# A change to a kernel

A Trainium2 kernel in raw Bass. Each change is traced through the code before it is run; then its result is given, and at the end why.

## The inputs

From the reference program:

~~~python
kernel_name = 'mk_macaron_d1_jaxref_r8_67ffb7'
~~~

The reference program's inputs, by name, type and shape:

~~~text
L0_attn_x: float32 [8, 256, 128]
L0_attn_W_in: float32 [128, 512]
L0_attn_conv_w: float32 [256, 1, 4]
L0_attn_conv_b: float32 [256]
L0_attn_A_log: float32 [16]
L0_attn_D: float32 [256]
L0_attn_W_x: float32 [256, 96]
L0_attn_W_dt: float32 [64, 256]
L0_attn_b_dt: float32 [256]
L0_attn_W_out: float32 [256, 128]
L0_ffn_ln1_g: float32 [128]
L0_ffn_ln1_b: float32 [128]
L0_ffn_attn_w: float32 [128, 128]
L0_ffn_ln2_g: float32 [128]
L0_ffn_ln2_b: float32 [128]
L0_ffn_gate_w: float32 [8, 128]
L0_ffn_gate_proj: float32 [8, 512, 128]
L0_ffn_up_proj: float32 [8, 512, 128]
L0_ffn_down_proj: float32 [8, 128, 512]
~~~

## The kernel

This version passes the check below. Parts that the changes do not touch are left out, as marked.

~~~python
from contextlib import ExitStack
import concourse.bass as bass
from concourse import mybir
ALU = mybir.AluOpType
ACT = mybir.ActivationFunctionType
F32 = mybir.dt.float32
BF16 = mybir.dt.bfloat16
U32 = mybir.dt.uint32
P = 128
D = 128
NT = 16
GT = 4
NG = NT // GT
GW = GT * P
NE = 8
FI = 512
NI = FI // P
DI = 256
NH = DI // P
NB = 8
L = 256
GB = GW // L
NS = 16
# ... lines 24 to 30 stand in the diff
    with ctx:
        def sb(name, shape, dt=F32):
            return ctx.enter_context(nc.sbuf_tensor(name, shape, dt))
        def sem(name):
            return ctx.enter_context(nc.semaphore(name))
        bank = ctx.enter_context(nc.psum_tensor("bank", [P, 8, 512], F32))
        x = sb("x", [P, NT, D])
        normed = sb("normed", [P, NT, D])
        x0 = sb("x0", [P, NT, D])
        hid = sb("hid", [P, NT, D])
        aT = sb("aT", [P, NT * P])
        tT = sb("tT", [P, NT * P])
        gate_w = sb("gate_w", [P, NE, FI])
        up_w = sb("up_w", [P, NE, FI])
        down_w = sb("down_w", [P, NE, NI, D])
        attn_w = sb("attn_w", [P, D])
        router_w = sb("router_w", [P, NE])
        ln_cols = sb("ln_cols", [P, 4])
        ident = sb("ident", [P, P])
        iota8 = sb("iota8", [P, NE])
        eps = sb("eps", [P, 1])
        stats = sb("stats", [P, NT, 6])
        mv = sb("mv", [P, NT, 2])
        std = sb("std", [P, NT])
        rstd = sb("rstd", [P, NT])
        logits = sb("logits", [P, NT, NE])
        top = sb("top", [P, NT, 8])
        topi = sb("topi", [P, NT, 8], U32)
        topf = sb("topf", [P, NT, 2])
# ... lines 60 to 68 stand in the diff
        w_in = sb("w_in", [P, 2 * DI])
        conv_w = sb("conv_w", [P, NH, KC])
        cols = sb("cols", [P, 3, NH])
        w_dtlr = sb("w_dtlr", [P, NH, DR])
        w_bc = sb("w_bc", [P, NH, 3 * 2 * NS])
        w_dt = sb("w_dt", [DR, DI])
        w_out = sb("w_out", [P, NH, D])
        a_col = sb("a_col", [P, NS])
        u_raw = sb("u_raw", [P, NH, NB, L + KC - 1])
        dt = u_raw[:].rearrange("p h b l -> p (h b l)")[:, 0:NH * NB * L].rearrange("p (h b l) -> p h b l", h=NH, b=NB)
# ... lines 79 to 85 stand in the diff
        sel = sb("sel", [96, 2 * NS, P], BF16)
        sp_relu, sp_tmp = sg, act
        sp_exp = aT[:, 0:2 * GW].rearrange("p (s n) -> p s n", s=2)
        sp_ln = aT[:, 2 * GW:4 * GW].rearrange("p (s n) -> p s n", s=2)
        yg = aT[:, 0:NH * GW].rearrange("p (s n) -> p s n", s=NH)
        def scan_buffer(t):
            return t[:].rearrange("p a b -> p (a b)").rearrange("p (s n) -> p s n", s=2)
        decay = scan_buffer(normed)
# ... lines 94 to 99 stand in the diff
        dve_step = sem("dve_step"); act_step = sem("act_step")
        var_ready = sem("var_ready"); std_ready = sem("std_ready"); normed_ready = sem("normed_ready")
# ... lines 102 to 116 stand in the diff
        block = ctx.enter_context(nc.Block())
        LN_RUNS = 2 + 2 + 1 + 2
        FFN_LN = [[0, 1, 2], [4, 5, 6]]
        MAMBA_LN = 3
        TURN = {1: 0, 2: 1, 3: 2, 5: 3, 6: 4}
        @block.sync
        def _(sp):
            sp.dma_start(x[:], a["x"].rearrange("(t p) d -> p t d", p=P)).then_inc(x_in, 16)
            sp.dma_start(ln_cols[:], a["ln_cols"]).then_inc(small_in, 16)
            sp.dma_start(attn_w[:], a["attn_w"]).then_inc(small_in, 16)
            sp.dma_start(router_w[:], a["router_w"]).then_inc(small_in, 16)
            sp.dma_start(gate_w[:], a["gate_w"]).then_inc(big_in, 16)
            sp.dma_start(up_w[:], a["up_w"]).then_inc(big_in, 16)
            sp.dma_start(down_w[:], a["down_w"]).then_inc(big_in, 16)
            sp.dma_start(w_in[:], a["w_in"]).then_inc(mamba_in, 16)
            sp.dma_start(conv_w[:], a["conv_w"]).then_inc(mamba_in, 16)
            sp.dma_start(cols[:], a["cols"]).then_inc(mamba_in, 16)
            sp.dma_start(w_dtlr[:], a["w_dtlr"]).then_inc(mamba_in, 16)
            sp.dma_start(w_bc[:], a["w_bc"]).then_inc(mamba_in, 16)
# ... lines 136 to 145 stand in the diff
            g.memset(ident[:], 0.0).then_inc(pool_step, 1)
            g.memset(sel[:], 0.0).then_inc(pool_step, 1)
# ... lines 148 to 154 stand in the diff
                ins = g.affine_select(out=sel[:], in_=sel[:], compare_op=ALU.not_equal, fill=1.0, base=-32 * part,
# ... lines 156 to 181 stand in the diff
                e, l, r, t = sp_exp[:, s, :], sp_ln[:, s, :], sp_relu[:, s, :], sp_tmp[:, s, :]
                d = dt[:, h, GB * gq:GB * (gq + 1), :].rearrange("p b l -> p (b l)")
                uq = u[:, h, GB * gq:GB * (gq + 1), :].rearrange("p b l -> p (b l)")
                pool.wait_ge(sp_ready, q + 1)
                for ins in (lambda: g.tensor_scalar(t, e, 1.0, 1.0, ALU.add, ALU.subtract),
                            lambda: g.tensor_tensor(t, e, t, ALU.subtract),
                            lambda: g.tensor_tensor(t, t, l, ALU.add),
                            lambda: g.tensor_tensor(d, t, r, ALU.add)):
                    ins().then_inc(pool_step, 1)
# ... lines 191 to 197 stand in the diff
            def std_of(k):
                eng.wait_ge(var_ready, k + 1)
                s.activation(std[:], mv[:, :, 1], ACT.Sqrt, bias=eps[:, 0:1]).then_inc(std_ready, 1)
            def turned_out(k, dst, scale, bias):
                for g in range(NG):
                    n = NG * TURN[k] + g
                    eng.wait_ge(turned, n + 1)
                    s.activation(dst[:, bass.ts(g, GW)], bank[:, n % 2, :], ACT.Identity, bias=bias, scale=scale)\
                        .then_inc(turned_used, 1)
            def ffn(r):
                base = STEPS * r
                std_of(FFN_LN[r][0])
                std_of(FFN_LN[r][1])
                turned_out(FFN_LN[r][1], aT, ln_cols[:, 0:1], ln_cols[:, 1:2])
                std_of(FFN_LN[r][2])
                turned_out(FFN_LN[r][2], tT, ln_cols[:, 2:3], ln_cols[:, 3:4])
                eng.wait_ge(gap_ready, r + 1)
                s.activation(ew[:], gap[:], ACT.Exp).then_inc(ew_ready, 1)
                def silu(n, p):
                    eng.wait_ge(gu_ready, n + 1)
                    eng.wait_ge(mul_done, n + 1)
                    s.activation(sg[:, p, :], bank[:, p, :], ACT.Silu).then_inc(silu_done, 1)
                def evac(n, p):
# ... lines 221 to 240 stand in the diff
            eng.wait_ge(mamba_in, MAMBA_LOADS)
            for g in range(NG):
                eng.wait_ge(uz_ready, g + 1)
                for h in range(NH):
                    s.activation(u_raw[:, h, GB * g:GB * (g + 1), KC - 1:],
                                 bank[:, 4 + h, :].rearrange("p (b l) -> p b l", l=L), ACT.Copy)
                    s.activation(u[:, h, GB * g:GB * (g + 1), :].rearrange("p b l -> p (b l)"), bank[:, 4 + h, :],
                                 ACT.Identity, bias=cols[:, 0, h:h + 1], scale=conv_w[:, h, KC - 1:KC])
                for h in range(NH):
                    ins = s.activation(zs[:, h, bass.ts(g, GW)], bank[:, 6 + h, :], ACT.Silu)
                ins.then_inc(uz_used, 1)
            for h in range(NH):
                eng.wait_ge(conv_done, h + 1)
                uh = u[:, h, :, :].rearrange("p b l -> p (b l)")
                s.activation(uh, uh, ACT.Silu).then_inc(u_ready, 1)
            s.activation(a_col[:], a_col[:], ACT.Exp).then_inc(act_step, 1)
            eng.wait_ge(act_step, 1)
            s.activation(a_col[:], a_col[:], ACT.Copy, scale=-1.0).then_inc(act_step, 1)
            for g in range(NG):
                eng.wait_ge(bcx_ready, g + 1)
                s.activation(dtlr[:, bass.ts(g, GW)], bank[0:DR, g % 2, :], ACT.Copy).then_inc(dtlr_ready, 1)
            for q in range(NG * NH):
                h = q % NH
                p = q % 2
                eng.wait_ge(dtx_ready, q + 1)
                if q >= 2:
                    eng.wait_ge(dt_ready, q - 1)
                x_in_bank = bank[:, 4 + q % 4, :]
                s.activation(sp_exp[:, p, :], x_in_bank, ACT.Abs, bias=cols[:, 2, h:h + 1]).then_inc(act_step, 1)
                s.activation(sp_relu[:, p, :], x_in_bank, ACT.Relu, bias=cols[:, 2, h:h + 1]).then_inc(dtx_used, 1)
                eng.wait_ge(act_step, 2 * q + 3)
                s.activation(sp_exp[:, p, :], sp_exp[:, p, :], ACT.Exp, scale=-1.0).then_inc(act_step, 1)
                eng.wait_ge(act_step, 2 * q + 4)
                s.activation(sp_ln[:, p, :], sp_exp[:, p, :], ACT.Ln, bias=1.0).then_inc(sp_ready, 1)
            eng.wait_ge(zero_ready, 1)
            eng.wait_ge(dt_ready, NG * NH)
            eng.sem_inc(decay_ready, AHEAD)
            decay_v = decay.rearrange("p s (h b l) -> p s h b l", h=NH, b=GB)
            with eng.Fori(0, NG) as c:
                for n in range(NS):
                    m = c * NS + n
                    eng.wait_ge(scan_done, m + 1)
                    eng.sem_inc(decay_begun, 1)
                    for h in range(NH):
                        ins = s.activation(decay_v[:, n % 2, h, :, 1:L], dt[:, h, bass.ts(c, GB), 1:L],
                                           ACT.Exp, scale=a_col[:, n:n + 1])
# ... lines 287 to 289 left out
        def _(pe):
            t = nc.tensor
            def turn_group(k, g):
                n = NG * TURN[k] + g
                pe.wait_ge(normed_ready, n + 1)
                if n >= 2:
                    pe.wait_ge(turned_used, n - 1)
                for i in range(GT):
                    ins = t.transpose(bank[:, n % 2, bass.ts(i, P)], normed[:, GT * g + i, :], ident[:])
                ins.then_inc(turned, 1)
            def ffn(r):
                base = STEPS * r
                k1, k2 = FFN_LN[r][1:]
                for g in range(NG):
                    turn_group(k1, g)
                    n = NG * r + g
                    pe.wait_ge(turned_used, NG * TURN[k1] + g + 1)
                    if n >= 2:
                        pe.wait_ge(attn_used, n - 1)
                    for i in range(GT):
                        ins = t.matmul(bank[:, 2 + g % 2, bass.ts(i, P)], aT[:, bass.ts(GT * g + i, P)], attn_w[:],
                                       start=True, stop=True)
                    ins.then_inc(attn_ready, 1)
                for g in range(NG):
                    turn_group(k2, g)
                    pe.wait_ge(turned_used, NG * TURN[k2] + g + 1)
                    for i in range(GT):
                        j = GT * g + i
# ... lines 318 to 370 stand in the diff
            ffn(0)
            for g in range(NG):
                turn_group(MAMBA_LN, g)
            pe.wait_ge(mamba_in, MAMBA_LOADS)
            for g in range(NG):
                pe.wait_ge(turned_used, NG * TURN[MAMBA_LN] + g + 1)
                if g == 0:
                    pe.wait_ge(x_ready, 1)
                else:
                    pe.wait_ge(uz_used, g)
                for q in range(2 * NH):
                    ins = t.matmul(bank[:, 4 + q, :], w_in[:, bass.ts(q, P)], aT[:, bass.ts(g, GW)], start=True, stop=True)
                ins.then_inc(uz_ready, 1)
            pe.wait_ge(u_ready, NH)
            for g in range(NG):
# ... lines 386 to 388 left out
                for h in range(NH):
                    t.matmul(bank[0:DR, g % 2, :], w_dtlr[:, h, :], u[:, h, GB * g:GB * (g + 1), :].rearrange("p b l -> p (b l)"),
                             start=(h == 0), stop=(h == NH - 1))
                for h in range(NH):
                    ins = t.matmul(bank[0:96, 2 + g % 2, :], w_bc[:, h, :], u[:, h, GB * g:GB * (g + 1), :].rearrange("p b l -> p (b l)"),
                                   start=(h == 0), stop=(h == NH - 1))
                ins.then_inc(bcx_ready, 1)
            pe.wait_ge(uz_used, NG)
            for q in range(NG * NH):
# ... lines 398 to 400 left out
                t.matmul(bank[:, 4 + q % 4, :], w_dt[:, bass.ts(q % NH, P)], dtlr[:, bass.ts(q // NH, GW)],
                         start=True, stop=True).then_inc(dtx_ready, 1)
            pe.wait_ge(bc_split, NG)
            pe.wait_ge(dtx_used, NG * NH)
            pe.sem_inc(bc_ready, AHEAD)
            pe.sem_inc(y_added, AHEAD)
            with pe.Fori(0, NG) as c:
                def spread(n):
                    m = c * NS + n
                    pe.wait_ge(read_done, m + 1)
                    t.matmul(bank[:, n % 2, :], sel[:, n, :], bc_hi[:, bass.ts(c, GW)], start=True, stop=True)
                    t.matmul(bank[:, 2 + n % 2, :], sel[:, NS + n, :], bc_hi[:, bass.ts(c, GW)], start=True, stop=True)\
# ... lines 413 to 415 left out
                for n in range(NS):
                    m = c * NS + n
                    pe.wait_ge(read_done, m + 1 + AHEAD)
                    if n == 0:
                        pe.wait_ge(y_used, c + 1)
                    for h in range(NH):
                        ins = t.matmul(bank[:, 4 + h, :], ident[:], read[:, n % 2, bass.ts(h, GW)],
# ... lines 423 to 427 left out
                for i in range(GT):
                    for h in range(NH):
                        ins = t.matmul(bank[:, 6, bass.ts(i, P)], yg[:, h, bass.ts(i, P)], w_out[:, h, :],
# ... lines 431 to 434 left out
        def _(dve):
            v = nc.vector
            count = [0]
            def settle(ins):
                count[0] += 1
                ins.then_inc(dve_step, 1)
                dve.wait_ge(dve_step, count[0])
            def layer_norm(k, src, dst):
                for j in range(NT):
                    ins = v.bn_stats(stats[:, j, :], src[:, j, :])
                settle(ins)
# ... lines 446 to 449 left out
                settle(v.reciprocal(rstd[:], std[:]))
                for j in range(NT):
                    ins = v.tensor_scalar(dst[:, j, :], src[:, j, :], mv[:, j, 0:1], rstd[:, j:j + 1],
                                          ALU.subtract, ALU.mult)
                    if k in TURN and j % GT == GT - 1:
                        ins.then_inc(normed_ready, 1)
                if k not in TURN:
                    settle(ins)
            def ffn(r):
                base = STEPS * r
                k0, k1, k2 = FFN_LN[r]
                layer_norm(k0, x, x0)
                layer_norm(k1, x0, normed)
                for g in range(NG):
                    dve.wait_ge(attn_ready, NG * r + g + 1)
                    ins = v.tensor_tensor(hid[:, GT * g:GT * (g + 1), :],
                                          bank[:, 2 + g % 2, :].rearrange("p (t d) -> p t d", d=D),
                                          x0[:, GT * g:GT * (g + 1), :], ALU.add)
                    ins.then_inc(attn_used, 1)
                dve.wait_ge(attn_used, NG * (r + 1))
                layer_norm(k2, hid, normed)
                dve.wait_ge(logits_ready, r + 1)
                settle(v.tensor_copy(logits[:].rearrange("p t e -> p (t e)"), bank[:, 7, 0:NT * NE]))
                for j in range(NT):
                    ins = v.max(top[:, j, :], logits[:, j, :])
                settle(ins)
                v.tensor_tensor(gap[:], top[:, :, 1], top[:, :, 0], ALU.subtract).then_inc(gap_ready, 1)
                for j in range(NT):
                    ins = v.max_index(topi[:, j, :], top[:, j, :], logits[:, j, :])
                settle(ins)
                settle(v.tensor_copy(topf[:], topi[:, :, 0:2]))
                dve.wait_ge(ew_ready, r + 1)
                settle(v.tensor_scalar(w[:, 1, :], ew[:], 1.0, None, ALU.add))
# ... lines 483 to 520 stand in the diff
            dve.wait_ge(uz_used, NG)
            for h in range(NH):
                for k in range(KC - 1):
                    ins = v.scalar_tensor_tensor(out=u[:, h, :, :], in0=u_raw[:, h, :, k:k + L], scalar=conv_w[:, h, k:k + 1],
                                                 in1=u[:, h, :, :], op0=ALU.mult, op1=ALU.add)
                    if k < KC - 2:
                        settle(ins)
                ins.then_inc(conv_done, 1)
            for g in range(NG):
                hi = bc_hi[:, bass.ts(g, GW)]
                src = bank[0:96, 2 + g % 2, :]
                dve.wait_ge(bcx_ready, g + 1)
                settle(v.tensor_copy(hi, src))
                settle(v.tensor_tensor(bc_r1, src, hi, ALU.subtract))
                settle(v.tensor_copy(bc_mid[:], bc_r1))
                settle(v.tensor_tensor(bc_r2, bc_r1, bc_mid[:], ALU.subtract))
                v.tensor_copy(hi[32:64, :], bc_mid[32:64, :])
                v.tensor_copy(hi[64:96, :], bc_r2[64:96, :]).then_inc(bc_split, 1)
            dve.wait_ge(dt_ready, NG * NH)
            dve.sem_inc(scan_done, AHEAD)
            dve.sem_inc(read_done, AHEAD)
            dve.sem_inc(y_used, 1)
            wide = [P, NH, GW]
            with dve.Fori(0, NG) as c:
                def drive_of(n):
                    m = c * NS + n
                    dve.wait_ge(bc_ready, m + 1 + AHEAD)
                    v.tensor_tensor(drive[:, n % 2, :].rearrange("p (h t) -> p h t", h=NH), dtu[:, :, bass.ts(c, GW)],
                                    bank[:, n % 2, :].unsqueeze(1).to_broadcast(wide), ALU.mult).then_inc(drive_done, 1)
                drive_of(0)
                for n in range(NS):
                    m = c * NS + n
                    dve.wait_ge(decay_ready, m + 1 + AHEAD)
                    dve.wait_ge(drive_done, m + 1)
                    v.tensor_tensor_scan(out=state[:, n % 2, :], data0=decay[:, n % 2, :], data1=drive[:, n % 2, :],
                                         initial=0.0, op0=ALU.mult, op1=ALU.add).then_inc(scan_done, 1)
                    if n + 1 < NS:
                        drive_of(n + 1)
                    dve.wait_ge(scan_done, m + 1 + AHEAD)
                    dve.wait_ge(y_added, m + 1)
                    v.tensor_tensor(read[:, n % 2, :].rearrange("p (h t) -> p h t", h=NH),
                                    state[:, n % 2, :].rearrange("p (h t) -> p h t", h=NH),
                                    bank[:, 2 + n % 2, :].unsqueeze(1).to_broadcast(wide), ALU.mult).then_inc(read_done, 1)
                dve.wait_ge(y_added, c * NS + (NS + AHEAD))
                for h in range(NH):
                    uc = u[:, h, bass.ts(c, GB), :].rearrange("p b l -> p (b l)")
                    ins = v.scalar_tensor_tensor(out=yg[:, h, :], in0=uc, scalar=cols[:, 1, h:h + 1],
                                                 in1=bank[:, 4 + h, :], op0=ALU.mult, op1=ALU.add)
                ins.then_inc(y_used, 1)
                dve.wait_ge(y_used, c + 2)
                v.tensor_tensor(yg, yg, zs[:, :, bass.ts(c, GW)], ALU.mult).then_inc(yg_ready, 1)
                dve.wait_ge(proj_ready, c + 1)
                xc = x[:, bass.ts(c, GT), :].rearrange("p t d -> p (t d)")
                v.tensor_tensor(xc, bank[:, 6, :], xc, ALU.add).then_inc(x_added, 1)
            dve.wait_ge(x_added, NG)
            dve.sem_inc(x_ready, 1)
            ffn(1)
def kernel(**inputs):
# ... lines 579 to 581 left out
    def of(name):
        return np.asarray(inputs["L0_" + name])
    wx = of("attn_W_x").reshape(NH, P, DR + 2 * NS).transpose(1, 0, 2)
    arrays = {
        "x": of("attn_x").reshape(NT * P, D),
        "ln_cols": np.stack([of("ffn_ln1_g"), of("ffn_ln1_b"), of("ffn_ln2_g"), of("ffn_ln2_b")], axis=1),
        "attn_w": of("ffn_attn_w").T,
        "router_w": of("ffn_gate_w").T,
        "gate_w": of("ffn_gate_proj").transpose(2, 0, 1),
        "up_w": of("ffn_up_proj").transpose(2, 0, 1),
        "down_w": of("ffn_down_proj").reshape(NE, D, NI, P).transpose(3, 0, 2, 1),
        "w_in": of("attn_W_in"),
        "conv_w": of("attn_conv_w").reshape(NH, P, KC).transpose(1, 0, 2),
        "cols": np.stack([of("attn_conv_b"), of("attn_D"), of("attn_b_dt")]).reshape(3, NH, P).transpose(2, 0, 1),
        "w_dtlr": wx[:, :, 0:DR],
        "w_bc": np.concatenate([wx[:, :, DR:]] * 3, axis=2),
        "w_dt": of("attn_W_dt"),
        "w_out": of("attn_W_out").reshape(NH, P, D).transpose(1, 0, 2),
        "A_log": of("attn_A_log"),
# ... lines 601 to 603 left out
    aps = {k[3:]: nc.dram_tensor(k, v.shape, mybir.dt.from_np(v.dtype), kind="ExternalInput").ap()
           for k, v in arrays.items()}
    out = nc.dram_tensor("out", (NT * P, D), F32, kind="ExternalOutput").ap()
    macaron(nc, aps, out)
    r = run_bass_kernel_spmd(nc, [arrays], core_ids=[0])
    return r.results[0]["out"].reshape(NB, L, D)
~~~

## The check

Each version is built for the chip and then run in the instruction-level simulator with its race detector on. The run must end, and the outputs must be finite and agree with the reference within bounds. A version can fail by a data race, a semaphore race, a deadlock, NaN or inf, wrong values, a read of memory that it has not written, or a refusal by the build. The simulator fills memory that was never written with NaN and refuses most reads of bytes that still belong to an earlier tile. The race detector takes semaphore waits and drains, with what follows from them, as order. Queue order serves between TensorE's matmuls and transposes, except in the row-tile case below; on another engine it does not order a compute instruction's write after an earlier compute instruction's read, whatever the distance. It also counts as data races, when nothing orders them, two engines on one PSUM bank and 32-partition quadrant, reads included; two matmuls from different row tiles of one tiling mode into one bank and quadrant; and two Pool instructions in which different Q7 cores both read or both write the same 16 partitions, the cores being counted from each operand's start partition. A wait on an engine's compute instruction covers its earlier compute instructions. Most reads of SBUF or PSUM bytes last written under another tensor's name are refused, padding included.

## Change 1, to the kernel above

~~~diff
--- before.py
+++ after.py
@@ -24,7 +24,11 @@
 DR = 64
 KC = 4
 EPS = 1e-5
-STEPS = NT * NE
+TOPK = 2
+NA = TOPK * NT
+RING = 4
+STEPS = -(-((TOPK * NT * P - NE) // P + NE) // RING) * RING
+NOWHERE = TOPK * NT * P
 AHEAD = 2
 def macaron(nc, a, out):
     ctx = ExitStack()
@@ -60,9 +64,34 @@
         gap = sb("gap", [P, NT])
         ew = sb("ew", [P, NT])
         w = sb("w", [P, 2, NT])
-        pick = sb("pick", [P, NT, NE])
-        comb = sb("comb", [P, NT, NE])
+        rows = sb("rows", [P, RING, D])
         tile = sb("tile", [P, 2, P])
+        y_row = sb("y_row", [P, RING, D])
+        upper = sb("upper", [P, P])
+        ones = sb("ones", [P, P])
+        iota_lane = sb("iota_lane", [P, P])
+        lane = sb("lane", [P, 1])
+        hot = sb("hot", [P, TOPK, NT, NE])
+        both = sb("both", [P, NT, NE])
+        tot = sb("tot", [P, NE, NT])
+        incl = sb("incl", [P, NE, NT])
+        keep = sb("keep", [P, NE, NT])
+        over = sb("over", [P, NE, NT])
+        e_tiles = sb("e_tiles", [P, NE])
+        e_end = sb("e_end", [P, NE])
+        e_base = sb("e_base", [P, NE])
+        slot = sb("slot", [P, NA])
+        slot_i = sb("slot_i", [P, 3, NA], U32)
+        slot_f = sb("slot_f", [P, 2, NA])
+        found = sb("found", [P, 3, STEPS])
+        dest_f = sb("dest_f", [P, STEPS])
+        dest = sb("dest", [P, STEPS], U32)
+        source = sb("source", [P, STEPS], U32)
+        dest_now = sb("dest_now", [P, RING], U32)
+        source_now = sb("source_now", [P, RING], U32)
+        past = sb("past", [P, STEPS, NE])
+        expert_f = sb("expert_f", [P, STEPS])
+        expert = sb("expert", [P, STEPS], mybir.dt.int32)
         sg = sb("sg", [P, 2, FI])
         act = sb("act", [P, 2, FI])
         actT = sb("actT", [P, 2, FI])
@@ -79,7 +108,10 @@
         u = sb("u", [P, NH, NB, L])
         zs = sb("zs", [P, NH, NT * P])
         dtu = sb("dtu", [P, NH, NT * P])
-        dtlr = sb("dtlr", [DR, NT * P])
+        dtlr = tT[0:DR, :]
+        hots = dtu[:].rearrange("p h n -> p (h n)").bitcast(BF16)
+        low_hot = hots[:, 0:NA * P].rearrange("p (c n) -> p c n", c=NA)
+        high_hot = hots[:, NA * P:NA * (P + 3 * STEPS)].rearrange("p (c a n) -> p c a n", c=NA, a=3)
         bc_hi = sb("bc_hi", [96, NT * P], BF16)
         bc_mid = sb("bc_mid", [96, GW], BF16)
         bc_r1, bc_r2 = actT[0:96, 0, :], actT[0:96, 1, :]
@@ -94,6 +126,15 @@
         drive = scan_buffer(x0)
         state = scan_buffer(hid)
         read = tT[:].rearrange("p (s n) -> p s n", s=2)
+        t_rows = nc.dram_tensor("t_rows", [NT * P, D], F32, kind="Internal").ap()
+        y_rows = nc.dram_tensor("y_rows", [TOPK * NT * P, D], F32, kind="Internal").ap()
+        t_out = sem("t_out")
+        gathered = [sem(f"gathered{b}") for b in range(RING)]
+        y_sent = [sem(f"y_sent{b}") for b in range(RING)]
+        y_back = [sem(f"y_back{g}") for g in range(NG)]
+        both_ready = sem("both_ready"); ranks_ready = sem("ranks_ready"); hot_ready = sem("hot_ready")
+        found_ready = sem("found_ready"); plan_ready = sem("plan_ready")
+        in_turned = sem("in_turned"); in_taken = sem("in_taken"); y_taken = sem("y_taken")
         x_in = sem("x_in"); small_in = sem("small_in"); big_in = sem("big_in"); mamba_in = sem("mamba_in")
         out_sent = sem("out_sent")
         consts = sem("consts"); pool_step = sem("pool_step")
@@ -102,15 +143,15 @@
         turned = sem("turned"); turned_used = sem("turned_used")
         attn_ready = sem("attn_ready"); attn_used = sem("attn_used")
         logits_ready = sem("logits_ready"); gap_ready = sem("gap_ready"); ew_ready = sem("ew_ready")
-        tile_ready = sem("tile_ready"); gu_ready = sem("gu_ready"); silu_done = sem("silu_done")
+        gu_ready = sem("gu_ready"); silu_done = sem("silu_done")
         mul_done = sem("mul_done"); turn_done = sem("turn_done"); evac_done = sem("evac_done")
-        down_done = sem("down_done"); acc_done = sem("acc_done")
+        down_done = sem("down_done")
         x_ready = sem("x_ready")
         uz_ready = sem("uz_ready"); uz_used = sem("uz_used")
         conv_done = sem("conv_done"); u_ready = sem("u_ready")
         bcx_ready = sem("bcx_ready"); bc_split = sem("bc_split"); dtlr_ready = sem("dtlr_ready")
         dtx_ready = sem("dtx_ready"); dtx_used = sem("dtx_used"); sp_ready = sem("sp_ready"); x_added = sem("x_added")
-        dt_ready = sem("dt_ready"); zero_ready = sem("zero_ready"); decay_begun = sem("decay_begun")
+        dt_ready = sem("dt_ready"); wait_carrier = sem("wait_carrier"); row_free = sem("row_free"); zero_ready = sem("zero_ready"); index_ready = sem("index_ready"); decay_begun = sem("decay_begun")
         bc_ready = sem("bc_ready"); decay_ready = sem("decay_ready"); drive_done = sem("drive_done")
         scan_done = sem("scan_done"); read_done = sem("read_done"); y_added = sem("y_added")
         yg_ready = sem("yg_ready"); y_used = sem("y_used"); proj_ready = sem("proj_ready")
@@ -136,10 +177,20 @@
             sp.dma_start(w_dt[:], a["w_dt"]).then_inc(mamba_in, 16)
             sp.dma_start(w_out[:], a["w_out"]).then_inc(mamba_in, 16)
             sp.dma_start(a_col[:], a["A_log"].partition_broadcast(P)).then_inc(mamba_in, 16)
+            for r in range(2):
+                sp.wait_ge(normed_ready, NG * (TURN[FFN_LN[r][2]] + 1))
+                sp.dma_start(t_rows.rearrange("(t p) d -> p t d", p=P), normed[:]).then_inc(t_out, 16)
+                for b in range(RING):
+                    sp.wait_ge(y_sent[b], 16 * (r + 1) * STEPS // RING)
+                y_view = y_rows.rearrange("(k g t p) d -> g k p t d", k=TOPK, g=NG, p=P)
+                for g in range(NG):
+                    for k, dst in ((0, normed), (1, x0)):
+                        sp.dma_start(dst[:, GT * g:GT * (g + 1), :], y_view[g, k]).then_inc(y_back[g], 16)
             sp.wait_ge(x_ready, 3)
             sp.dma_start(out.rearrange("(t p) d -> p t d", p=P), x[:]).then_inc(out_sent, 16)
             sp.wait_ge(out_sent, 16)
         MAMBA_LOADS = 16 * 8
+        CONSTS = 10
         @block.gpsimd
         def _(pool):
             g = nc.gpsimd
@@ -148,7 +199,15 @@
             g.memset(eps[:], EPS).then_inc(consts, 1)
             g.iota(iota8[:], [[1, NE]], base=0, channel_multiplier=0, allow_small_or_imprecise_dtypes=True).then_inc(consts, 1)
             g.memset(u_raw[:, :, :, 0:KC - 1], 0.0).then_inc(consts, 1)
-            pool.wait_ge(pool_step, 2)
+            g.memset(ones[:], 1.0).then_inc(consts, 1)
+            g.memset(upper[:], 1.0).then_inc(pool_step, 1)
+            g.memset(keep[:], 1.0).then_inc(pool_step, 1)
+            g.iota(iota_lane[:], [[1, P]], base=0, channel_multiplier=0, allow_small_or_imprecise_dtypes=True).then_inc(consts, 1)
+            g.iota(lane[:], [[0, 1]], base=0, channel_multiplier=1, allow_small_or_imprecise_dtypes=True).then_inc(consts, 1)
+            pool.wait_ge(pool_step, 4)
+            g.memset(keep[:, :, 0:1], 0.0).then_inc(consts, 1)
+            g.affine_select(out=upper[:], in_=upper[:], compare_op=ALU.is_gt, fill=0.0, base=0,
+                            pattern=[[1, P]], channel_multiplier=-1).then_inc(consts, 1)
             g.affine_select(out=ident[:], in_=ident[:], compare_op=ALU.not_equal, fill=1.0, base=0,
                             pattern=[[-1, P]], channel_multiplier=1).then_inc(consts, 1)
             for part in range(3):
@@ -156,26 +215,56 @@
                                       pattern=[[-1, 2 * NS], [0, P]], channel_multiplier=1)
                 if part < 2:
                     ins.then_inc(pool_step, 1)
-                    pool.wait_ge(pool_step, 3 + part)
+                    pool.wait_ge(pool_step, 5 + part)
                 else:
                     ins.then_inc(consts, 1)
-            def token_tiles(r):
+            def gather_and_scatter(r):
                 base = STEPS * r
-                def copy(t, parity, free):
-                    if free is not None:
-                        pool.wait_ge(gu_ready, free)
-                    g.tensor_copy(tile[:, parity, :], tT[:, bass.ts(t, P)]).then_inc(tile_ready, 1)
-                pool.wait_ge(turned_used, NG * (TURN[FFN_LN[r][2]] + 1))
-                for t in range(2):
-                    copy(t, t, base - NE * (2 - t) + NE if r else None)
-                with pool.Fori(1, NT // 2) as tt:
-                    for k in range(2):
-                        copy(2 * tt + k, k, (2 * tt + k) * NE + (base - NE))
-            token_tiles(0)
+                def gather(b):
+                    g.indirect_dma_start(out=rows[:, b, :], out_offset=None, in_=t_rows,
+                                         in_offset=bass.IndirectOffsetOnAxis(ap=source_now[:, b:b + 1], axis=0),
+                                         bounds_check=NT * P - 1, oob_is_err=False).then_inc(gathered[b], 16)
+                def scatter(n, b):
+                    pool.wait_ge(y_taken, n + (base + 2))
+                    pool.sem_inc(wait_carrier, 1)
+                    g.indirect_dma_start(out=y_rows, out_offset=bass.IndirectOffsetOnAxis(ap=dest_now[:, b:b + 1], axis=0),
+                                         in_=y_row[:, b, :], in_offset=None,
+                                         bounds_check=NOWHERE - 1, oob_is_err=False).then_inc(y_sent[b], 16)
+                def index(of, now, n, b):
+                    g.tensor_copy(now[:, b:b + 1], of[:, bass.ds(n, 1)]).then_inc(index_ready, 1)
+                pool.wait_ge(plan_ready, r + 1)
+                pool.wait_ge(t_out, 16 * (r + 1))
+                t0 = 16 * (base // RING)
+                for b in range(RING):
+                    index(source, source_now, b, b)
+                    pool.wait_ge(index_ready, 2 * base + b + 1)
+                    gather(b)
+                def turn(q, gather_more=True):
+                    for b in range(RING):
+                        n = q * RING + b
+                        if gather_more:
+                            pool.wait_ge(gathered[b], q * 16 + (t0 + 16))
+                            index(source, source_now, n + RING, b)
+                        if not (r == 0 and isinstance(q, int) and q == 0):
+                            pool.wait_ge(y_sent[b], q * 16 + t0)
+                        pool.sem_inc(row_free, 1)
+                        index(dest, dest_now, n, b)
+                        if gather_more:
+                            pool.wait_ge(index_ready, n * 2 + (2 * base + RING + 2))
+                            pool.wait_ge(in_turned, n + (base + 1))
+                            pool.sem_inc(wait_carrier, 1)
+                            gather(b)
+                        else:
+                            pool.wait_ge(index_ready, n + (2 * base + STEPS + 1))
+                        scatter(n, b)
+                turn(0)
+                with pool.Fori(1, STEPS // RING - 1) as q:
+                    turn(q)
+                turn(STEPS // RING - 1, gather_more=False)
+            gather_and_scatter(0)
             pool.wait_ge(turned, NG * (TURN[MAMBA_LN] + 1))
             g.memset(decay.rearrange("p s (b l) -> p s b l", l=L)[:, :, :, 0:1], 0.0).then_inc(zero_ready, 1)
-            steps = 2
-            steps = 4
+            steps = 6
             for q in range(NG * NH):
                 gq, h = q // NH, q % NH
                 s = q % 2
@@ -191,7 +280,7 @@
                     steps += 1
                     pool.wait_ge(pool_step, steps)
                 g.tensor_tensor(dtu[:, h, bass.ts(gq, GW)], d, uq, ALU.mult).then_inc(dt_ready, 1)
-            token_tiles(1)
+            gather_and_scatter(1)
         @block.scalar
         def _(eng):
             s = nc.scalar
@@ -221,20 +310,30 @@
                     eng.wait_ge(turn_done, n + 1 + AHEAD)
                     eng.wait_ge(down_done, n + 1)
                     s.activation(actT[:, p, :], bank[:, 4 + p, :], ACT.Copy).then_inc(evac_done, 1)
+                def take_in(n, p):
+                    eng.wait_ge(in_turned, n + 1)
+                    s.activation(tile[:, p, :], bank[:, 7, 0:P], ACT.Identity, bias=ln_cols[:, 3:4], scale=ln_cols[:, 2:3])\
+                        .then_inc(in_taken, 1)
+                def step(n, k, ahead=2):
+                    if ahead > 0:
+                        silu(n + 1, (k + 1) % 2)
+                    if ahead > 1:
+                        take_in(n + 2, k % 2)
+                    evac(n, k % 2)
+                take_in(base, 0)
+                take_in(base + 1, 1)
                 silu(base, 0)
-                with eng.Fori(0, NT - 1) as j:
-                    for k in range(NE):
-                        silu(j * NE + (base + k + 1), (k + 1) % 2)
-                        evac(j * NE + (base + k), k % 2)
-                for k in range(NE):
-                    n = base + STEPS - NE + k
-                    if k < NE - 1:
-                        silu(n + 1, (k + 1) % 2)
-                    evac(n, k % 2)
-            eng.wait_ge(consts, 5)
+                step(base, 0)
+                with eng.Fori(0, STEPS // RING - 1) as q:
+                    for k in range(1, RING + 1):
+                        step(q * RING + (base + k), k)
+                for k in range(1, RING):
+                    step(base + STEPS - RING + k, k, RING - 1 - k)
+            eng.wait_ge(consts, CONSTS)
             eng.wait_ge(small_in, 16 * 3)
             eng.sem_inc(silu_done, AHEAD)
             eng.sem_inc(evac_done, AHEAD)
+            eng.sem_inc(in_taken, 1)
             ffn(0)
             std_of(MAMBA_LN)
             turned_out(MAMBA_LN, aT, 1.0, 0.0)
@@ -318,53 +417,67 @@
                         ins = t.matmul(bank[:, 7, bass.ts(j, NE)], tT[:, bass.ts(j, P)], router_w[:],
                                        start=True, stop=True)
                 ins.then_inc(logits_ready, 1)
-                pe.wait_ge(gap_ready, r + 1)
-                def gate_up(n, p, e, q):
-                    if e == 0:
-                        pe.wait_ge(tile_ready, q)
+                pe.wait_ge(both_ready, r + 1)
+                pe_flat = both[:].rearrange("p t e -> p (t e)")
+                t.matmul(bank[:, 6, 0:NT * NE], upper[:], pe_flat, start=True, stop=True)
+                t.matmul(bank[:, 6, 128:128 + NT * NE], ones[:], pe_flat, start=True, stop=True).then_inc(ranks_ready, 1)
+                pe.wait_ge(hot_ready, r + 1)
+                for c in range(NA):
+                    ins = t.matmul(bank[:, 7, 0:3 * STEPS], low_hot[:, c, :],
+                                   high_hot[:, c, :, :].rearrange("p a n -> p (a n)"), start=(c == 0), stop=(c == NA - 1))
+                ins.then_inc(found_ready, 1)
+                def turn_in(n, k, turn):
+                    pe.wait_ge(gathered[k % RING], turn)
+                    pe.wait_ge(in_taken, n + 1)
+                    t.transpose(bank[:, 7, 0:P], rows[:, k % RING, :], ident[:]).then_inc(in_turned, 1)
+                def gate_up(n, k, m):
+                    e = pe.value_load(expert[0:1, bass.ds(m, 1)], min_val=0, max_val=NE - 1)
+                    pe.wait_ge(in_taken, n + 1 + 1)
                     pe.wait_ge(silu_done, n + 1)
                     pe.wait_ge(mul_done, n + 1)
-                    t.matmul(bank[:, p, :], tile[:, q_parity(q), :], gate_w[:, e, :], start=True, stop=True)
-                    t.matmul(bank[:, 2 + p, :], tile[:, q_parity(q), :], up_w[:, e, :], start=True, stop=True)\
-                        .then_inc(gu_ready, 1)
-                parity_of = {}
-                def q_parity(q):
-                    return parity_of["now"]
+                    t.matmul(bank[:, k % 2, :], tile[:, k % 2, :], gate_w[:, bass.ds(e, 1), :].rearrange("p a n -> p (a n)"),
+                             start=True, stop=True)
+                    t.matmul(bank[:, 2 + k % 2, :], tile[:, k % 2, :], up_w[:, bass.ds(e, 1), :].rearrange("p a n -> p (a n)"),
+                             start=True, stop=True).then_inc(gu_ready, 1)
                 def turn(n, p):
                     pe.wait_ge(mul_done, n + 1 + AHEAD)
                     pe.wait_ge(evac_done, n + 1)
                     for i in range(NI):
                         ins = t.transpose(bank[:, 4 + p, bass.ts(i, P)], act[:, p, bass.ts(i, P)], ident[:])
                     ins.then_inc(turn_done, 1)
-                def down(n, p, e):
+                def down(n, p, m):
+                    e = pe.value_load(expert[0:1, bass.ds(m, 1)], min_val=0, max_val=NE - 1)
                     pe.wait_ge(evac_done, n + 1 + AHEAD)
-                    pe.wait_ge(acc_done, n + 1)
+                    pe.wait_ge(y_taken, n + 1)
                     for i in range(NI):
-                        ins = t.matmul(bank[:, 6 + p, 0:D], actT[:, p, bass.ts(i, P)], down_w[:, e, i, :],
+                        ins = t.matmul(bank[:, 6, 0:D], actT[:, p, bass.ts(i, P)],
+                                       down_w[:, bass.ds(e, 1), i, :].rearrange("p a n -> p (a n)"),
                                        start=(i == 0), stop=(i == NI - 1))
                     ins.then_inc(down_done, 1)
-                def step(n, k, tiles, first=False, last=False):
-                    k1 = k + 1
-                    if not last:
-                        parity_of["now"] = (k1 // NE) % 2
-                        gate_up(n + 1, k1 % 2, k1 % NE, tiles(k1 // NE))
+                def step(m, k, turns, ahead=2, first=False):
+                    n = m + base
+                    if ahead > 0:
+                        gate_up(n + 1, k + 1, m + 1)
                     turn(n, k % 2)
+                    if ahead > 1:
+                        turn_in(n + 2, k + 2, turns((k + 2) // RING))
                     if not first:
-                        down(n - 1, (k - 1) % 2, (k - 1) % NE)
+                        down(n - 1, (k - 1) % 2, m - 1)
+                pe.wait_ge(plan_ready, r + 1)
                 pe.wait_ge(big_in, 16 * 3)
-                t0 = NT * r
-                parity_of["now"] = 0
-                gate_up(base, 0, 0, t0 + 1)
-                for k in range(NE):
-                    step(base + k, k, lambda d: t0 + d + 1, first=(k == 0))
-                with pe.Fori(0, NT // 2 - 1) as jj:
-                    for k in range(NE, 3 * NE):
-                        step(jj * (2 * NE) + (base + k), k, lambda d: jj * 2 + (t0 + d + 1))
-                for k in range(NE):
-                    kk = STEPS - NE + k
-                    step(base + kk, kk, lambda d: t0 + d + 1, last=(k == NE - 1))
-                down(base + STEPS - 1, (STEPS - 1) % 2, NE - 1)
-            pe.wait_ge(consts, 5)
+                t0 = 16 * (base // RING)
+                turn_in(base, 0, t0 + 16)
+                turn_in(base + 1, 1, t0 + 16)
+                gate_up(base, 0, 0)
+                step(0, 0, lambda d: t0 + 16 * d + 16, first=True)
+                with pe.Fori(0, STEPS // RING - 1) as q:
+                    for k in range(1, RING + 1):
+                        step(q * RING + k, k, lambda d: q * 16 + (t0 + 16 * d + 16))
+                for k in range(1, RING):
+                    m = STEPS - RING + k
+                    step(m, m, lambda d: t0 + 16 * d + 16, ahead=RING - 1 - k)
+                down(base + STEPS - 1, (STEPS - 1) % 2, STEPS - 1)
+            pe.wait_ge(consts, CONSTS)
             pe.wait_ge(small_in, 16 * 3)
             pe.sem_inc(turn_done, AHEAD)
             pe.sem_inc(down_done, AHEAD)
@@ -483,38 +596,91 @@
                 settle(v.reciprocal(w[:, 0, :], w[:, 1, :]))
                 settle(v.tensor_tensor(w[:, 1, :], w[:, 0, :], ew[:], ALU.mult))
                 full = [P, NT, NE]
-                for k, dst in ((0, comb), (1, pick)):
-                    settle(v.tensor_tensor(dst[:], iota8[:].unsqueeze(1).to_broadcast(full),
+                for k in range(TOPK):
+                    settle(v.tensor_tensor(hot[:, k], iota8[:].unsqueeze(1).to_broadcast(full),
                                            topf[:, :, k:k + 1].to_broadcast(full), ALU.is_equal))
-                    settle(v.tensor_tensor(dst[:], dst[:], w[:, k, :].unsqueeze(2).to_broadcast(full), ALU.mult))
-                settle(v.tensor_tensor(comb[:], comb[:], pick[:], ALU.add))
+                v.tensor_tensor(both[:], hot[:, 0], hot[:, 1], ALU.add).then_inc(both_ready, 1)
+                dve.wait_ge(ranks_ready, r + 1)
+                settle(v.tensor_copy(tot[:], bank[:, 6, 128:128 + NT * NE].rearrange("p (t e) -> p e t", e=NE)))
+                flat = [t[:].rearrange("p e t -> p (e t)") for t in (keep, tot, incl)]
+                settle(v.tensor_tensor_scan(out=flat[2], data0=flat[0], data1=flat[1], initial=0.0,
+                                            op0=ALU.mult, op1=ALU.add))
+                settle(v.tensor_scalar(over[:], iota_lane[:, 0:NT].unsqueeze(1).to_broadcast([P, NE, NT]), float(P), None, ALU.mult))
+                settle(v.tensor_tensor(over[:], incl[:, :, NT - 1:NT].to_broadcast([P, NE, NT]), over[:], ALU.is_gt))
+                settle(v.tensor_reduce(e_tiles[:], over[:], mybir.AxisListType.X, ALU.add))
+                settle(v.tensor_tensor_scan(out=e_end[:], data0=ones[:, 0:NE], data1=e_tiles[:], initial=0.0,
+                                            op0=ALU.mult, op1=ALU.add))
+                settle(v.tensor_tensor(e_base[:], e_end[:], e_tiles[:], ALU.subtract))
+                settle(v.tensor_scalar(e_base[:], e_base[:], float(P), None, ALU.mult))
+                settle(v.tensor_tensor(incl[:], incl[:], tot[:], ALU.subtract))
+                settle(v.tensor_tensor(incl[:], incl[:], e_base[:].unsqueeze(2).to_broadcast([P, NE, NT]), ALU.add))
+                place = both[:]
+                settle(v.tensor_tensor(place, bank[:, 6, 0:NT * NE].rearrange("p (t e) -> p t e", e=NE),
+                                       incl[:].rearrange("p e t -> p t e"), ALU.add))
+                for k in range(TOPK):
+                    settle(v.tensor_tensor(hot[:, k], hot[:, k], place, ALU.mult))
+                settle(v.tensor_reduce(slot[:], hot[:].rearrange("p k t e -> p (k t) e"), mybir.AxisListType.X, ALU.add))
+                settle(v.tensor_copy(slot_i[:, 0, :], slot[:]))
+                v.tensor_scalar(slot_i[:, 1, :], slot_i[:, 0, :], P - 1, None, ALU.bitwise_and)
+                settle(v.tensor_scalar(slot_i[:, 2, :], slot_i[:, 0, :], P.bit_length() - 1, None, ALU.logical_shift_right))
+                settle(v.tensor_copy(slot_f[:], slot_i[:, 1:3, :]))
+                v.tensor_tensor(low_hot, iota_lane[:].unsqueeze(1).to_broadcast([P, NA, P]),
+                                slot_f[:, 0, :].unsqueeze(2).to_broadcast([P, NA, P]), ALU.is_equal)
+                settle(v.tensor_tensor(high_hot[:, :, 0, :], iota_lane[:, 0:STEPS].unsqueeze(1).to_broadcast([P, NA, STEPS]),
+                                       slot_f[:, 1, :].unsqueeze(2).to_broadcast([P, NA, STEPS]), ALU.is_equal))
+                v.tensor_scalar(high_hot[:, :, 1, :], high_hot[:, :, 0, :], lane[:, 0:1], None, ALU.mult)
+                v.tensor_tensor(high_hot[:, :, 2, :], high_hot[:, :, 0, :],
+                                iota_lane[:, 0:NA].unsqueeze(2).to_broadcast([P, NA, STEPS]), ALU.mult).then_inc(hot_ready, 1)
+                wide = [P, STEPS, NE]
+                settle(v.tensor_tensor(past[:], e_end[:].unsqueeze(1).to_broadcast(wide),
+                                       iota_lane[:, 0:STEPS].unsqueeze(2).to_broadcast(wide), ALU.is_le))
+                settle(v.tensor_reduce(expert_f[:], past[:], mybir.AxisListType.X, ALU.add))
+                settle(v.tensor_scalar(expert_f[:], expert_f[:], float(NE - 1), None, ALU.min))
+                v.tensor_copy(expert[:], expert_f[:])
+                dve.wait_ge(found_ready, r + 1)
+                settle(v.tensor_copy(found[:].rearrange("p a n -> p (a n)"), bank[:, 7, 0:3 * STEPS]))
+                settle(v.scalar_tensor_tensor(out=dest_f[:], in0=found[:, 2, :], scalar=float(P), in1=found[:, 1, :],
+                                              op0=ALU.mult, op1=ALU.add))
+                settle(v.tensor_copy(dest[:], dest_f[:]))
+                settle(v.tensor_scalar(source[:], dest[:], NT * P - 1, None, ALU.bitwise_and))
+                settle(v.tensor_scalar(found[:, 0, :], found[:, 0, :], -float(NOWHERE), float(NOWHERE), ALU.mult, ALU.add))
+                settle(v.tensor_tensor(dest_f[:], dest_f[:], found[:, 0, :], ALU.add))
+                v.tensor_copy(dest[:], dest_f[:]).then_inc(plan_ready, 1)
                 def mul(n, p):
                     dve.wait_ge(silu_done, n + 1 + AHEAD)
                     dve.wait_ge(turn_done, n + 1)
                     v.tensor_tensor(act[:, p, :], bank[:, 2 + p, :], sg[:, p, :], ALU.mult).then_inc(mul_done, 1)
-                def acc(n, p, j, e):
+                def take(n, k):
+                    dve.wait_ge(row_free, n + 1)
                     dve.wait_ge(down_done, n + 1 + AHEAD)
-                    dve.wait_ge(acc_done, n + AHEAD)
-                    v.scalar_tensor_tensor(out=hid[:, j, :], in0=bank[:, 6 + p, 0:D], scalar=comb[:, j, e:e + 1],
-                                           in1=hid[:, j, :], op0=ALU.mult, op1=ALU.add).then_inc(acc_done, 1)
-                for k in range(NE):
-                    mul(base + k, k % 2)
-                    if k >= 2:
-                        acc(base + k - 2, k % 2, 0, k - 2)
-                with dve.Fori(1, NT) as j:
-                    jm = j - 1
-                    for k in range(NE):
-                        mul(j * NE + (base + k), k % 2)
-                        acc(j * NE + (base + k - 2), k % 2, j if k >= 2 else jm, (k - 2) % NE)
-                for k in range(NE, NE + 2):
-                    acc(base + STEPS - NE + k - 2, k % 2, NT - 1, k - 2)
-                dve.wait_ge(acc_done, base + STEPS + AHEAD)
-                settle(v.scalar_tensor_tensor(out=x[:], in0=hid[:], scalar=0.5, in1=x[:], op0=ALU.mult, op1=ALU.add))
+                    v.tensor_copy(y_row[:, k % RING, :], bank[:, 6, 0:D]).then_inc(y_taken, 1)
+                def step(n, k, first=False):
+                    mul(n, k % 2)
+                    if not first:
+                        take(n - 1, k - 1)
+                step(base, 0, first=True)
+                with dve.Fori(0, STEPS // RING - 1) as q:
+                    for k in range(1, RING + 1):
+                        step(q * RING + (base + k), k)
+                for k in range(STEPS - RING + 1, STEPS):
+                    step(base + k, k)
+                take(base + STEPS - 1, STEPS - 1)
+                for g in range(NG):
+                    dve.wait_ge(y_back[g], 16 * TOPK * (r + 1))
+                    for k, src in ((0, normed), (1, x0)):
+                        for j in range(GT * g, GT * (g + 1)):
+                            ins = v.scalar_tensor_tensor(out=hid[:, j, :], in0=src[:, j, :], scalar=w[:, k, j:j + 1],
+                                                         in1=hid[:, j, :], op0=ALU.mult, op1=ALU.add)
+                        settle(ins)
+                    now = slice(GT * g, GT * (g + 1))
+                    ins = v.scalar_tensor_tensor(out=x[:, now, :], in0=hid[:, now, :], scalar=0.5, in1=x[:, now, :],
+                                                 op0=ALU.mult, op1=ALU.add)
+                settle(ins)
                 dve.sem_inc(x_ready, 1)
             dve.wait_ge(x_in, 16)
-            dve.wait_ge(consts, 5)
+            dve.wait_ge(consts, CONSTS)
             dve.sem_inc(mul_done, AHEAD)
-            dve.sem_inc(acc_done, AHEAD)
+            dve.sem_inc(y_taken, 1)
             ffn(0)
             layer_norm(MAMBA_LN, x, normed)
             dve.wait_ge(mamba_in, MAMBA_LOADS)
~~~

### Trace

1. Hunks in order.
- Constants: `TOPK`, `NA`=32, `RING`=4, a new `STEPS`, `NOWHERE`=4096.
- SBUF: `pick` and `comb` go; planning buffers, `rows` and `y_row` arrive.
- `dtlr` becomes `tT[0:DR, :]`; `hots` is a bf16 view of `dtu`.
- DRAM `t_rows`, `y_rows`; semaphores per ring slot; `tile_ready` and `acc_done` go.
- SP: writes tokens out, reads results back into `normed` and `x0`.
- Pool: ten constants, then gather and scatter rings.
- ACT: `take_in` from bank 7.
- PE: rank matmuls in bank 6, table matmul in bank 7, `turn_in`, weights indexed by a loaded expert, `down` only in bank 6.
- DVE: routing plan, `take`, final combine.

2. Counts. (4096-8)//128 = 31, plus 8 is 39, rounded up to 40, so `STEPS`=40. The tiles over eight experts, each rounded up, cannot exceed 39, so 40 suffices. `found` is 120 columns, inside one bank. `hots` holds 8192 bf16 values; 4096 + 3840 = 7936 are used.

3. Does SBUF still fit? Bytes per partition: the six D-wide buffers 49152; three expert weights 49152; small items from `attn_w` to `w` 3668; new block with `tile` 13700; `sg`, `act`, `actT` 12288; Mamba weights and `a_col` 5496; `u_raw` 16576; `u`, `zs`, `dtu` 49152; `bc_hi`, `bc_mid`, `sel` 13312. The sum is 212496. Rounding small tensors to 32 adds 112, giving 212608. The Trainium skill (SBUF page) leaves about 208 KiB, 212992, after descriptor scratch. It fits by a few hundred bytes; moving `dtlr` saved 8192. This is narrow.

4. Constants. `pool_step` gets ident, sel, upper, keep = 4, and the wait is 4; two sel selects make 5 and 6, with waits `5 + part`; later `steps = 6` agrees. `consts`: eps, iota8, u_raw, ones, iota_lane, lane, keep, upper, ident, sel = 10 = `CONSTS`. `keep[:, :, 0:1]` is rewritten only after the wait for 4.

5. Plan values. `upper[p, m]` is 1 for m > p, so the first matmul gives an exclusive rank among lanes; `ones` gives tile totals on all lanes. The scan resets where `keep` is 0. `over` counts t with total > 128t, which is the ceiling; at most 16 since a token names an expert once. `e_base` is the exclusive end times 128. `place` adds rank, earlier tiles and base. The low seven bits and the rest form `low_hot` and `high_hot`. Lane values to 127 and column values to 31 are exact in bf16. `found` gives filled, lane, c; `dest` = 128c + lane = k·2048 + token. Empty slots get 0 + 4096, beyond `bounds_check=NOWHERE - 1`, and source 0. Is every `y_rows` row written? Each (k, token) has its own slot, so yes.

6. Plan ordering. Is an unsettled DVE result read? `v.tensor_scalar(slot_i[:, 1, :]...)` precedes a settled instruction, which covers it. `low_hot` precedes a settled one, and `hot_ready` sits on the last high write. `both` is overwritten by `place` after `ranks_ready`, so PE's read is over. `dest` is rewritten after `source` settles. Each two-input instruction has at most one PSUM tensor. `expert` is covered by `plan_ready`, for which PE waits before `value_load`; the value is capped at 7.

7. Banks. Bank 6: rank matmuls, DVE reads, then `down` only after `plan_ready`, which DVE raises later. The second `start=True` clears bits, not data, so ranks survive. Bank 7: logits are copied and settled before `hot_ready`; `found` is copied before `plan_ready`; `turn_in` follows. `turn_in(n)` waits `in_taken` n+1: the seed 1 admits n=0, and n=1 needs take 0. Banks 0 and 1: ACT's `turned_out` reads precede its `take_in`, on which `gate_up` waits.

8. Pool counts. `index_ready`: 4, then eight a turn for nine turns, then 4 = 80 = 2·STEPS. First turn, b=0: source makes 5, dest 6; the wait is 0+0+4+2 = 6. Turn 5, n=20+b: 4+40+2b+2 equals 2n+6. Last turn: prior 76, wait 36+b+41 = 77+b. These agree, and 2·base=80 carries to round 1. `gathered[b]`: one start plus nine, 160 a round; turn q waits 16(q+1). `y_sent[b]`: turn q waits 16q, ten a round, and SP waits 160. One DMA per slot semaphore is in flight. `source_now` is rewritten after `gathered[b]`, `dest_now` after `y_sent[b]`, so neither index is replaced under a DMA.

9. Can the ring deadlock? Scatter n waits `y_taken` n+2, thus take n, thus `down(n)`, which PE issues in step n+1 after `turn_in(n+3)`. Its gather was issued at Pool position n-1. For n=0, row 3 is one of the first four. `take(n)` needs `row_free` n+1, raised at position n before its scatter. The preceding `in_turned` n waits concern earlier rows. `down(n)` needs take n-1, issued by DVE before mul n+1; PE's turn n+1 needs that mul. No cycle appears at a middle step.

10. Loop ends. `Fori(0, 9)` with k 1 to 4 covers 1 to 36; the tail is 37 to 39. At 37 `ahead` is 2: `gate_up(38)`, `turn_in(39)` waiting t0+160; at 38 it is 1; at 39 it is 0, then the last `down`. ACT and DVE match. Parities hold as 36 is divisible by 4.

11. Data slots. `gather(b)` for n+4 waits `in_turned` n+1, so `rows` was consumed. `take_in(n+2)` overwrites the tile of n after `in_turned` n+3, issued behind `gate_up(n)` on PE. The Trainium skill (TensorE page) says matmuls complete in program order. `y_row` is reused only after `row_free`.

12. DRAM and return. SP writes `t_rows` after 8 and 20 `normed_ready`, matching `TURN` 1 and 4. Does the y_back write into `normed` race the t_rows read? All `y_sent` waits descend from Pool's `t_out` wait. PE's transposes and DVE's `x0` reads precede that chain too. Both y_back DMAs of a group must total 32, then 64: the full amount. Round 1 scatter comes after `plan_ready`, after DVE's y_back waits.

13. Aliases. `dtlr` in `tT`: router reads are earlier; DVE's `read` writes follow `dt_ready`, downstream of every `dtx_ready`. `dtu`: Pool's Mamba writes follow `plan_ready`, after `found`; round 1 hot writes follow DVE's own waits. Names are shared views, so no stale-name read. `hid` accumulation settles per k; `x` settles last, before `x_ready`.

14. What remains open: register use by `value_load` in loops, whose allocation the Trainium skill does not give, and the narrow SBUF margin. No printed line shows a failure. The riskiest new access is the ring's reuse of `rows` by an indirect gather, closed by `pool.wait_ge(in_turned, n + (base + 1))`. The forecast is a pass, with a build refusal as the main remaining danger.

Verdict before the run: it passes the check (chance of passing: 77 in 100).

### Result

The version passed the check.

## Why change 1 passed

A near version failed with a data race:

~~~text
RaceCondition: Single-core race (core 0)
WRITE(source_now) without proper synchronization with prior op READ(source_now) that updates gathered0 to 16, but this WRITE only waited on gathered0 >= 0.
Prior Instruction I-133 :  PL DMACopy out=[dt.float32@rows_set:[[512, 128], [1, 128]]] in=[dt.float32@t_rows_set:[[128, 2048], [1, 128]], dt.uint32@source_now_set:[[4, 128], [1, 1]], R[Pool_val_2047_131]] queue=qPoolDynamic mode=Copy oob_is_err=False cce_op=AluOpType.bypass single_packet=False ant_dge_precooked=False  update:S[gathered0]+=16
[cut]
~~~

From that version to this one (the hunks that bear on the fault; 5 others are left out):

~~~diff
--- before.py
+++ after.py
@@ -234,22 +235,31 @@
                 pool.wait_ge(plan_ready, r + 1)
                 pool.wait_ge(t_out, 16 * (r + 1))
+                t0 = 16 * (base // RING)
                 for b in range(RING):
                     index(source, source_now, b, b)
                     pool.wait_ge(index_ready, 2 * base + b + 1)
                     gather(b)
-                with pool.Fori(0, STEPS // RING - 1) as q:
+                def turn(q, gather_more=True):
                     for b in range(RING):
                         n = q * RING + b
-                        index(source, source_now, n + RING, b)
+                        if gather_more:
+                            pool.wait_ge(gathered[b], q * 16 + (t0 + 16))
+                            index(source, source_now, n + RING, b)
+                        if not (r == 0 and isinstance(q, int) and q == 0):
+                            pool.wait_ge(y_sent[b], q * 16 + t0)
+                        pool.sem_inc(row_free, 1)
                         index(dest, dest_now, n, b)
-                        pool.wait_ge(index_ready, n * 2 + (2 * base + RING + 2))
-                        pool.wait_ge(in_turned, n + (base + 1))
-                        gather(b)
+                        if gather_more:
+                            pool.wait_ge(index_ready, n * 2 + (2 * base + RING + 2))
+                            pool.wait_ge(in_turned, n + (base + 1))
+                            pool.sem_inc(wait_carrier, 1)
+                            gather(b)
+                        else:
+                            pool.wait_ge(index_ready, n + (2 * base + STEPS + 1))
                         scatter(n, b)
-                for b in range(RING):
-                    n = STEPS - RING + b
-                    index(dest, dest_now, n, b)
-                    pool.wait_ge(index_ready, 2 * base + STEPS + n + 1)
-                    scatter(n, b)
+                turn(0)
+                with pool.Fori(1, STEPS // RING - 1) as q:
+                    turn(q)
+                turn(STEPS // RING - 1, gather_more=False)
             gather_and_scatter(0)
             pool.wait_ge(turned, NG * (TURN[MAMBA_LN] + 1))
~~~

Likely the easiest break is the gather index ring. Each indirect gather reads `source_now[:, b:b + 1]`, and four positions later Pool rewrites that column with `index(source, source_now, n + RING, b)`. This version first has `pool.wait_ge(gathered[b], q * 16 + (t0 + 16))`. At turn 0, round 0, slot 0 the wait is 16, the full count of the first gather; at turn 8 it is 144.

The near version made the rewrite with no such wait. Its message names a WRITE of `source_now` against I-133, a DMACopy reading `source_now` that "updates gathered0 to 16", while the write "only waited on gathered0 >= 0". The writing instruction is cut; it is likely the first loop trip's `index` for slot 0. `pool.wait_ge(in_turned, n + (base + 1))` stood after that rewrite, so it protected the next gather's `rows` slot and not the index.

The deciding rule is in the message: a write after an earlier read needs proper synchronization with that read, here a wait on the reading gather's semaphore `gathered[b]`. The DMA page agrees that only the full completion count shows a DMA's data has landed.

The same hunk adds `pool.wait_ge(y_sent[b], q * 16 + t0)` before `dest_now` is rewritten; the near version's `dest_now` rewrite was likely exposed too (not run as a separate failure). The simulator pass settles nothing about the chip.

The trace in hindsight. The forecast was right. Step 8 decided it: "`source_now` is rewritten after `gathered[b]`" is the line whose absence raced in the near version, and its counts recount correctly: 4 + 72 + 4 = 80 for `index_ready`, 10 × 16 = 160 for `gathered[b]` and for `y_sent[b]`.

Step 14 put the greatest risk on reuse of `rows`; the message shows the index buffer as the place that actually broke nearby.

The SBUF sum recounts to 212496, with rounding 212608, and the pass settles that the narrow margin and the `value_load` uses were accepted by the build. Step 14 left those two open because no page decided them.

To carry over. When an indirect DMA takes its offsets from a small reused ring, check the rewrite of the offset column separately from reuse of the data row: a wait for the full completion count of the DMA that reads it, placed before the rewrite, orders the two.
